# A change to a kernel

A Trainium2 kernel in raw Bass. Each change is traced through the code before it is run; then its result is given, and at the end why.

## The inputs

From the reference program:

~~~python
kernel_name = 'mk_xattn_ffn_d4_seqx_r8_3bca26'
~~~

The reference program's inputs, by name, type and shape:

~~~text
x: float32 [8, 128, 512]
ctx_4096: float32 [8, 128, 512]
mask_1x1xSxS2_ff0: float32 [1, 1, 128, 128]
L0_xattn_Wq: float32 [512, 512]
L0_xattn_Wk: float32 [512, 128]
L0_xattn_Wv: float32 [512, 128]
L0_xattn_Wo: float32 [512, 512]
L0_ffn_c1_w: float32 [16, 512]
L0_ffn_c2_w: float32 [1792, 16]
L0_ffn_w1: float32 [1792, 512]
L0_ffn_w2t: float32 [1792, 512]
L1_xattn_Wq: float32 [1536, 512]
L1_xattn_Wk: float32 [384, 512]
L1_xattn_Wv: float32 [384, 512]
L1_xattn_Wo: float32 [512, 1536]
L1_ffn_W: float32 [512, 512]
L1_ffn_b: float32 [512]
L1_ffn_lora_A: float32 [512, 16]
L1_ffn_lora_B: float32 [16, 512]
L2_xattn_Wq: float32 [4096, 512]
L2_xattn_Wk: float32 [1024, 512]
L2_xattn_Wv: float32 [1024, 512]
L2_xattn_Wo: float32 [512, 4096]
L2_xattn_q_norm_w: float32 [128]
L2_xattn_k_norm_w: float32 [128]
L2_ffn_weight: float32 [512, 512]
L3_ffn_w1: int32 [5504, 64]
L3_ffn_s1: float32 [11008]
L3_ffn_w2: int32 [5504, 64]
L3_ffn_s2: float32 [11008]
L3_ffn_w3: int32 [5504, 64]
L3_ffn_s3: float32 [11008]
~~~

## The kernel

This version passes the check below. Parts that the changes do not touch are left out, as marked.

~~~python
from contextlib import ExitStack
import concourse.bass as bass
from concourse import mybir
F32, F16, BF16, I32 = mybir.dt.float32, mybir.dt.float16, mybir.dt.bfloat16, mybir.dt.int32
ALU, ACT, AX = mybir.AluOpType, mybir.ActivationFunctionType, mybir.AxisListType
P = 128
B = 8
DIM = 512
KT = DIM // P
EPS = 1e-5
WS = 64.0
STAGES, START = 8, 0
class Steps:
    def __init__(self, sem, names):
        self.sem, self.place, self.n = sem, {k: i + 1 for i, k in enumerate(names)}, len(names)
    def count(self, name, turn=0):
        return turn * self.n + self.place[name]
class Banks:
    def __init__(self, K, name, banks, names):
        self.banks, k = banks, len(banks)
        self.slot = {u: i % k for i, u in enumerate(names)}
        self.nth = {u: i // k for i, u in enumerate(names)}
        self.per = [len(range(s, len(names), k)) for s in range(k)]
        self.filled_sems = [K.sem(f"{name}_filled{s}") for s in range(k)]
        self.freed_sems = [K.sem(f"{name}_freed{s}") for s in range(k)]
    def __getitem__(self, use):
        return self.banks[self.slot[use]]
    def filled(self, use):
        return self.filled_sems[self.slot[use]]
    def freed(self, use):
        return self.freed_sems[self.slot[use]]
    def n_free(self, use, turn=0):
        return turn * self.per[self.slot[use]] + self.nth[use] + 1
    def n_filled(self, use, turn=0):
        return turn * self.per[self.slot[use]] + self.nth[use] + 1
    def n_drained(self, use, turn=0):
        return turn * self.per[self.slot[use]] + self.nth[use] + 2
# ... lines 38 to 42 left out
class Kernel:
    def __init__(self, nc, ctx):
        self.nc, self.ctx = nc, ctx
        sb = lambda name, shape, dt: ctx.enter_context(nc.sbuf_tensor(name, shape, dt))
        self.x = sb("x_state", [P, B, DIM], F32)
        self.xn_hi, self.xn_lo = (sb(n, [P, KT, B * P], F16) for n in ("xn_hi", "xn_lo"))
        self.ctx_hi, self.ctx_lo = (sb(n, [P, KT, B * P], F16) for n in ("ctx_hi", "ctx_lo"))
        self.ident = sb("ident", [P, P], F32)
        self.ones = sb("ones", [P, P], F32)
        self.half = sb("half", [P, 32], F32)
        self.minus_one = sb("minus_one", [P, 4], F32)
        self.bank = [ctx.enter_context(nc.psum_tensor(f"bank{i}", [P, 512], F32)) for i in range(8)]
        self.in_use = []
    def sem(self, name):
        self.in_use.append(self.nc.alloc_semaphore(name=name))
        return self.in_use[-1]
# ... lines 59 to 62 left out
def load_and_turn_context(K, x_in, ctx_in):
    nc = K.nc
    with ExitStack() as c:
# ... lines 66 to 68 left out
        uses = list(range(B))
        ring = Banks(K, "cT", K.bank, uses)
        hi_done = Steps(K.sem("ctx_hi_done"), uses)
# ... lines 72 to 111 left out
class LayerNorm:
    def __init__(self, K, name, stack, banks, keep=None, turned=True):
        sb = lambda n, shape, dt: stack.enter_context(K.nc.sbuf_tensor(f"{name}_{n}", shape, dt))
        self.K, self.turned, self.uses = K, turned, list(range(B))
        self.stats, self.mv, self.rstd = sb("stats", [P, B, 6], F32), sb("mv", [P, B, 2], F32), sb("rstd", [P, B], F32)
        self.xn = keep if keep is not None else sb("xn", [P, B, DIM], F32)
        self.ring = Banks(K, f"{name}_b", banks, self.uses) if turned else None
        self.stats_done, self.rstd_done = K.sem(f"{name}_stats"), K.sem(f"{name}_rstd")
        self.xn_done = Steps(K.sem(f"{name}_xn_done"), self.uses)
        self.hi_done = Steps(K.sem(f"{name}_hi"), self.uses)
    def view(self, b):
        return self.ring[b][:, :].rearrange("p (k t) -> p k t", k=KT)
    def normalise(self, dve):
        K = self.K
        for b in range(B):
            dve.bn_stats(self.stats[:, b, :], K.x[:, b, :]).then_inc(self.stats_done, 1)
        for b in range(B):
            dve.wait_ge(self.stats_done, b + 1)
            dve.bn_aggr(self.mv[:, b, :], self.stats[:, b, :]).then_inc(self.stats_done, 1)
        dve.wait_ge(self.rstd_done, 2)
        for b in range(B):
            dve.tensor_scalar(self.xn[:, b, :], K.x[:, b, :], self.mv[:, b, 0:1], self.rstd[:, b:b + 1],
                              ALU.subtract, ALU.mult).then_inc(self.xn_done.sem, 1)
    def roots(self, pool):
# ... lines 136 to 140 left out
        ring = self.ring
        for freed in ring.freed_sems:
# ... lines 143 to 156 left out
    def low(self, dve):
        for b in self.uses:
            dve.wait_ge(self.hi_done.sem, self.hi_done.count(b))
            dve.wait_ge(self.ring.filled(b), self.ring.n_filled(b))
            dve.tensor_tensor(self.K.xn_lo[:, :, b * P:(b + 1) * P], self.view(b),
                              self.K.xn_hi[:, :, b * P:(b + 1) * P], ALU.subtract).then_inc(self.ring.freed(b), 1)
def layer_norm(K, name, keep=None, turned=True):
    with ExitStack() as c:
        norm = LayerNorm(K, name, c, K.bank, keep, turned)
        with K.nc.Block() as block:
# ... lines 167 to 177 left out
                    norm.turn(pe)
            @block.scalar
            def _(act):
# ... lines 181 to 208 stand in the diff
    scale = float(D) ** -0.5
    nt = A.key_tiles * B
    lag_turn, lag_mix, lag_out, lag_add = 1, 2, 3, 4
    heads_of = lambda j: range(j * A.per_unit, (j + 1) * A.per_unit)
    is_turn = lambda g, n: isinstance(g, int) and g == n
    with ExitStack() as c:
        sb = lambda n, shape, dt: c.enter_context(nc.sbuf_tensor(f"{N}_{n}", shape, dt))
        pair = lambda n, shape: (sb(n + "_hi", shape, F16), sb(n + "_lo", shape, F16))
        sem = lambda n: K.sem(f"{N}_{n}")
# ... lines 218 to 227 left out
        wq_p, wk_p = pair("wq", [P, KT, A.blocks * R]), pair("wk", [P, KT, R])
        wv_p, wo_p = pair("wv", [P, KT, A.value_dim]), pair("wo", [R, A.blocks, DIM])
        q_p, k_p, v_p = pair("q", [R, A.blocks, T]), pair("k", [R, nt * P]), pair("v", [P, nt, A.value_dim])
# ... lines 231 to 233 left out
        recip = [sb(f"recip{i}", [P, A.heads], F32) for i in range(4)]
        total = [sb(f"total{i}", [P, A.heads], F32) for i in range(2)]
        pt_p = [pair(f"pt{i}", [P, A.units, 512]) for i in range(2)]
        o_p = pair("o", [R, A.blocks, P])
# ... lines 238 to 255 stand in the diff
        ring, s_bank, pt_bank = take("made", [use for use in banked if use not in prep]), take("s", units), take("pt", units)
        o_bank, y_bank = take("o", list(range(B))), take("y", list(range(B)))
        early_units = range(min(A.units, A.banks["pt"]))
        late_units = range(len(early_units), A.units)
        every_bank = [ring, s_bank, pt_bank, o_bank, y_bank]
        if A.packed:
            ot_bank = take("ot", list(range(B)))
            every_bank.append(ot_bank)
        else:
            w_bank = take("w", prep)
# ... lines 266 to 276 stand in the diff
        normal_done = Steps(sem("normal_done"), units)
        pt_hi = Steps(sem("pt_hi"), units)
        o_hi = Steps(sem("o_hi"), list(range(B)))
        if A.packed:
            lo_done = Steps(sem("lo_done"), prep)
            kb_done = [Steps(sem(f"kb_done{half}"), list(range(B))) for half in range(2)]
# ... lines 283 to 296 stand in the diff
                return []
            return [(g, b)] if b >= 0 else [(g - 1, b + B)]
        def following(g, i):
            if not A.packed or i >= B or i == B - 1 and is_turn(g, G - 1):
# ... lines 301 to 315 left out
        def cols(t, k, b, n=P):
            return t[:, k, b * P:b * P + n]
        def views(use):
            kind = use[0] if isinstance(use, tuple) else use
            i = use[1]
            if use in ("wk", "wv"):
                dst = wk_p if use == "wk" else wv_p
                return [t[:, :, :] for t in dst], home(use)[use][:, 0:KT * R].rearrange("p (k r) -> p k r", k=KT), WS
            if kind == "wq":
                return ([t[:, :, i * R:(i + 1) * R] for t in wq_p],
# ... lines 326 to 331 stand in the diff
            if kind == "v":
                w = A.value_dim
                return ([t[:, per_v * i:per_v * (i + 1), :] for t in v_p],
                        home(use)[use][:, 0:per_v * w].rearrange("p (t w) -> p t w", t=per_v), 1.0 / WS)
            if A.key_tiles == 1:
                return ([t[:, i * 512:(i + 1) * 512] for t in k_p], home(use)[use][0:R, :],
                        wqk[:, 0:1] if A.normed else scale / WS)
# ... lines 339 to 344 stand in the diff
                         nk[:, :, 16 * kv:16 * kv + 16]) for kv in range(2) for r in range(4)]
            dst, nat = {"wq": (wq_p, nq), "wv": (wv_p, nv), "wo": (wo_p, no)}[use]
            return [([p[:, :, :] for p in dst], nat[:, :, :])]
        def o_view(b):
            return o_bank[b][0:R, :].rearrange("p (h q) -> p h q", h=A.blocks)
        def spread_keys(engine, half, g, b):
            if b % 4 == 0:
                engine.wait_ge(ring.freed(("k", b // 4)), ring.n_drained(("k", b // 4), g))
            for t, prev in lagged(g, b, 2):
                engine.wait_ge(s_bank.filled((prev, 1)), s_bank.n_filled((prev, 1), t))
# ... lines 355 to 357 left out
        with nc.Block() as block:
            @block.sync
            def _(sp):
                def load_qkv(g):
                    n = A.blocks * R
                    if A.packed:
                        rows = lambda w: w.rearrange("(k p) n -> p k n", p=P)
# ... lines 365 to 368 left out
                    else:
                        sp.dma_start(nk[:, :], wk[bass.ds(g * R, R), :]).then_inc(qkv_in, 16)
                        sp.dma_start(nv[:, :], wv[bass.ds(g * R, R), :]).then_inc(qkv_in, 16)
                        sp.dma_start(nq[:, :, :], wq[bass.ds(g * n, n), :].rearrange("(h d) n -> d h n", d=R)).then_inc(qkv_in, 16)
                def load_wo(g):
                    n = A.blocks * R
                    if A.packed:
                        sp.dma_start(no[:, 0, :], wo[bass.ds(g * P, P), :]).then_inc(wo_in, 16)
                    else:
                        sp.dma_start(no[:, :, :], wo.rearrange("(m p) c -> p m c", p=P)[:, :, bass.ds(g * n, n)]).then_inc(wo_in, 16)
                load_qkv(0)
                load_wo(0)
                if A.normed:
                    sp.dma_start(mk[:, :], mask[0, 0, :, :]).then_inc(col_in, 16)
                    sp.dma_start(wcol[:, 0:1], qw.rearrange("(d a) -> d a", a=1)).then_inc(col_in, 16)
                    sp.dma_start(wcol[:, 1:2], kw.rearrange("(d a) -> d a", a=1)).then_inc(col_in, 16)
                with sp.Fori(1, G) as g:
                    if A.packed:
                        sp.wait_ge(lo_done.sem, lo_done.count("wv", g - 1))
                        load_qkv(g)
                        sp.wait_ge(lo_done.sem, lo_done.count("wo", g - 1))
                        load_wo(g)
                    else:
                        sp.wait_ge(w_bank.filled(("wq", A.blocks - 1)), w_bank.n_filled(("wq", A.blocks - 1), g - 1))
                        load_qkv(g)
                        sp.wait_ge(w_bank.filled(("wo", A.blocks - 1)), w_bank.n_filled(("wo", A.blocks - 1), g - 1))
                        sp.sem_inc(wo_spent, 1)
                        load_wo(g)
            @block.tensor
            def _(pe):
                for banks in every_bank:
                    for freed in banks.freed_sems:
                        pe.sem_inc(freed, 1)
                def project(out, left, right):
                    for k in range(KT):
                        m = pair_matmul(pe, out, left(k), right(k), k == 0, k == KT - 1)
                    return m
                def weights_ready(g, use):
                    if A.packed:
                        pe.wait_ge(lo_done.sem, lo_done.count(use, g))
                    else:
                        pe.wait_ge(home(use).freed(use), home(use).n_drained(use, g))
                def turned_weight(g, use):
                    kind, i = (use, 0) if use in ("wk", "wv") else use
# ... lines 413 to 425 left out
                def keys(g, use):
# ... lines 427 to 439 left out
                def turned_keys(g, use):
                    pe.wait_ge(ring.freed(("kn", use[1])), ring.n_drained(("kn", use[1]), g))
# ... lines 442 to 444 left out
                def values(g, use):
# ... lines 446 to 453 left out
                def queries(g, use):
                    _, i, h = use
                    weights_ready(g, "wq" if A.packed else ("wq", i))
# ... lines 457 to 478 stand in the diff
                        for done in kb_done:
                            pe.wait_ge(done.sem, done.count(b, g))
                    for j in range(A.units):
                        pe.wait_ge(s_bank.freed((b, j)), s_bank.n_free((b, j), g))
# ... lines 483 to 488 left out
                        else:
                            w = A.key_tiles * P
                            keys = tuple(t[:, b * w:(b + 1) * w] for t in k_p)
                            for n, h in enumerate(heads_of(j)):
                                m = pair_matmul(pe, out[:, n * w:(n + 1) * w], q(h), keys, True, True)
                        m.then_inc(s_bank.filled((b, j)), 1)
                def turn_probs(g, b, units_now):
                    for j in units_now:
# ... lines 497 to 501 left out
                        for n in range(4):
                            t, h = divmod(n, A.per_unit)
                            src = h * A.key_tiles + t
# ... lines 505 to 532 left out
                def project_out(g, b):
                    if b == 0:
                        weights_ready(g, prep[-1])
                    banks = ot_bank if A.packed else o_bank
# ... lines 537 to 542 left out
                def step(g, i):
# ... lines 544 to 551 left out
                    for t, b in lagged(g, i, lag_turn):
                        turn_probs(t, b, late_units)
                    for t, b in lagged(g, i, lag_out):
                        project_out(t, b)
                    for t, use in planned(g, i + 0.5):
# ... lines 557 to 567 stand in the diff
            def _(act):
                def high_of_packed(g, use):
                    if use == "wq":
# ... lines 571 to 577 left out
                    for dst, nat in packed_weight(use):
                        m = act.activation(dst[0], nat, ACT.Copy, scale=WS)
                    m.then_inc(hi_done.sem, 1)
# ... lines 581 to 600 stand in the diff
                        act.activation(pt_p[b % 2][0][:, j, :], pt_bank[(b, j)][:, :], ACT.Copy).then_inc(pt_hi.sem, 1)
                def exponentials(g, i):
                    act.wait_ge(max_done.sem, max_done.count(i, g))
                    for t, b in lagged(g, i, 2):
                        if A.packed:
                            act.wait_ge(pt_bank.filled((b, A.units - 1)), pt_bank.n_filled((b, A.units - 1), t))
                        else:
                            act.wait_ge(normal_done.sem, normal_done.count((b, A.units - 1), t))
                    for j in range(A.units):
                        w = A.key_tiles * P
                        for n, h in enumerate(heads_of(j)):
                            src = masked[i % 2][:, h, :] if A.normed else s_bank[(i, j)][:, n * w:(n + 1) * w]
                            m = act.activation(probs[i % 2][:, j, n * w:(n + 1) * w], src, ACT.Exp,
                                               bias=negmax[i % 2][:, h:h + 1],
                                               accum_out=total[i % 2][:, h:h + 1])
                        if not A.normed:
                            m.then_inc(s_bank.freed((i, j)), 1)
                    if A.normed:
                        m.then_inc(exp_done.sem, 1)
                def step(g, i):
# ... lines 621 to 629 left out
                    for t, b in lagged(g, i, lag_turn):
                        high_of_probs(t, b, late_units)
                    for t, use in planned(g, i + 0.5):
                        high(t, use)
# ... lines 634 to 681 stand in the diff
                    for j in units_now:
                        dve.wait_ge(pt_hi.sem, pt_hi.count((b, j), g))
                        dve.wait_ge(pt_bank.filled((b, j)), pt_bank.n_filled((b, j), g))
                        dve.tensor_tensor(pt_p[b % 2][1][:, j, :], pt_bank[(b, j)][:, :], pt_p[b % 2][0][:, j, :],
                                          ALU.subtract).then_inc(pt_bank.freed((b, j)), 1)
                def maxima(g, i):
                    for t, b in lagged(g, i, 2):
                        if A.normed:
                            dve.wait_ge(exp_done.sem, exp_done.count(b, t))
                        else:
                            dve.wait_ge(s_bank.freed((b, A.units - 1)), s_bank.n_drained((b, A.units - 1), t))
# ... lines 693 to 704 stand in the diff
                        else:
                            m = dve.tensor_reduce(negmax[i % 2][:, j * A.per_unit:(j + 1) * A.per_unit],
                                                  s_bank[(i, j)][:, :].rearrange("p (h n) -> p h n", h=A.per_unit),
                                                  AX.X, ALU.max, negate=True)
                    m.then_inc(max_done.sem, 1)
                def add_to_x(g, i):
                    for t, b in lagged(g, i, lag_add):
                        dve.wait_ge(y_bank.filled(b), y_bank.n_filled(b, t))
                        dve.scalar_tensor_tensor(K.x[:, b, :], y_bank[b][:, :], 1.0 / WS, K.x[:, b, :],
                                                 ALU.mult, ALU.add).then_inc(y_bank.freed(b), 1)
                def step(g, i):
# ... lines 716 to 726 left out
                    for t, b in lagged(g, i, lag_turn):
                        low_of_probs(t, b, early_units)
                    for t, b in following(g, i):
                        spread_keys(dve, 0, t, b)
# ... lines 731 to 742 stand in the diff
                    for t, b in lagged(g, i, lag_mix) if A.packed else []:
                        dve.wait_ge(recip_done.sem, recip_done.count(b, t))
                        dve.wait_ge(o_bank.filled(b), o_bank.n_filled(b, t))
                        by_head = lambda r: r.rearrange("p (h n) -> p h n", h=A.heads)
# ... lines 747 to 749 left out
                    for t, b in lagged(g, i, lag_mix) if not A.packed else []:
                        dve.wait_ge(o_hi.sem, o_hi.count(b, t))
                        dve.wait_ge(o_bank.filled(b), o_bank.n_filled(b, t))
                        dve.tensor_tensor(o_p[1][:, :, :], o_view(b), o_p[0][:, :, :], ALU.subtract).then_inc(o_bank.freed(b), 1)
# ... lines 754 to 766 stand in the diff
                all_turns(dve, step)
# ... lines 768 to 782 stand in the diff
                    if i < B and not A.packed:
                        for t, b in lagged(g, i, 2):
                            pool.wait_ge(pt_bank.filled((b, A.units - 1)), pt_bank.n_filled((b, A.units - 1), t))
                        for j in range(A.units):
                            h0, n = j * A.per_unit, A.per_unit
                            if A.normed:
                                pool.wait_ge(exp_done.sem, exp_done.count(i, g))
                                pool.tensor_tensor(recip[i % 4][:, :], total[i % 2][:, :], K.minus_one[:, :], ALU.pow).then_inc(recip_done.sem, 1)
# ... lines 791 to 797 left out
                if A.packed:
                    pool.memset(spread[:, :, :], 1.0).then_inc(spread_done, 1)
                    pool.wait_ge(spread_done, 1)
                    pool.affine_select(out=spread[:, :, :], in_=spread[:, :, :], compare_op=ALU.is_ge, fill=0.0,
                                       base=0, pattern=[[-16, A.heads], [0, P]], channel_multiplier=1).then_inc(spread_done, 1)
# ... lines 803 to 809 stand in the diff
                    spread_keys(pool, 1, 0, 0)
                all_turns(pool, step)
class Layers:
    def __init__(self, name, hidden):
        self.name, self.hidden = name, hidden
        self.tiles = -(-hidden // P)
        self.last = hidden - (self.tiles - 1) * P
        self.pairs = self.tiles // 2
    def rows(self, f):
        return P if not isinstance(f, int) or f < self.tiles - 1 else self.last
def ffn(K, L, up_p, down_p, gate_p=None, first_of=None):
    nc, N = K.nc, L.name
    HT = B * P // 2
    with ExitStack() as c:
        sb = lambda n, shape, dt: c.enter_context(nc.sbuf_tensor(f"{N}_{n}", shape, dt))
# ... lines 825 to 831 left out
        hi_done, lo_done = per("hi"), per("lo")
        def over_tiles(eng, tile_pair):
            odd = L.tiles % 2
            with eng.Fori(0, 2) as half:
# ... lines 836 to 838 left out
                last = L.pairs - (0 if odd else 1)
# ... lines 840 to 842 left out
        with nc.Block() as block:
            @block.tensor
            def _(pe):
# ... lines 846 to 848 left out
                def tile_pair(half, tiles, first, last):
                    for f, j, turn in tiles:
                        n = L.rows(f)
                        pe.wait_ge(up_bank[j].freed("t"), up_bank[j].n_free("t", turn))
                        for k in range(KT):
                            cols = lambda t: t[:, k, bass.ds(half * HT, HT)]
# ... lines 855 to 858 left out
                        if gate_p:
                            for k in range(KT):
                                cols = lambda t: t[:, k, bass.ds(half * HT, HT)]
# ... lines 862 to 883 left out
            def _(act):
                def tile_pair(half, tiles, first, last):
                    for f, j, turn in tiles:
                        n = L.rows(f)
                        if gate_p:
                            act.wait_ge(up_bank[j].filled("t"), up_bank[j].n_filled("t", turn))
                            act.activation(act_f[j][0:n, :], up_bank[j]["t"][0:n, :], ACT.Silu,
                                                           scale=1.0 / WS).then_inc(up_bank[j].freed("t"), 1)
                        act.wait_ge((side_bank if gate_p else up_bank)[j].freed("t"), (side_bank if gate_p else up_bank)[j].n_drained("t", turn))
                        act.activation(h_hi[j][0:n, :], h[j][0:n, :], ACT.Copy,
                                                         scale=1.0 if gate_p else 1.0 / WS).then_inc(hi_done[j].sem, 1)
# ... lines 895 to 924 left out
def top_of_blocks_ffn(K, c1, c2, w1, w2):
    nc = K.nc
    HID, RANK, BLK = w1.shape[0], c1.shape[0], 32
    L = Layers("f0", HID)
    NT, PART = L.tiles, 448
    PARTS, PB = HID // PART, PART // BLK
    with ExitStack() as c:
        sb = lambda n, shape, dt, cc=c: cc.enter_context(nc.sbuf_tensor(f"f0_{n}", shape, dt))
# ... lines 933 to 935 left out
        before, ident16 = sb("before", [P, P], BF16), sb("ident16", [P, P], BF16)
        n2 = sb("n2", [P, NT, DIM], F32)
        with ExitStack() as cc:
# ... lines 939 to 943 left out
            without_xn = ["c1"] + c2_uses + [("w1", f) for f in range(NT)]
# ... lines 945 to 1038 left out
        s_bank = Banks(K, "f0_s", K.bank[0:4], list(range(PARTS)))
# ... lines 1040 to 1043 left out
        HT = NT // 2
# ... lines 1045 to 1114 left out
        ffn(K, L, w1_p, w2_p, first_of=(mask_t, before))
# ... lines 1116 to 1120 left out
        sb = lambda n, shape, dt: c.enter_context(nc.sbuf_tensor(f"f1_{n}", shape, dt))
# ... lines 1122 to 1129 left out
        ring = Banks(K, "f1_r", K.bank[0:4], ts)
        y_bank = Banks(K, "f1_y", K.bank[4:8], [0, 1, 2, 3])
        norm_xn = LayerNorm(K, "f1_n", c, K.bank[4:8])
        hi_done = Steps(K.sem("f1_hi"), ["b", "bias"] + ts)
# ... lines 1134 to 1227 left out
        sb = lambda n, shape, dt: c.enter_context(nc.sbuf_tensor(f"f2_{n}", shape, dt))
        nw, wq = sb("nw", [P, KT, DIM], F32), sb("wq", [P, KT, DIM], BF16)
        big, whole = sb("big", [P, 2], F32), sb("whole", [P, 2], F32)
        inv, scale, back, out_by = sb("inv", [P, 2], F32), sb("scale", [P, 2], F32), sb("back", [P, 2], F32), sb("out_by", [P, 1], F32)
# ... lines 1232 to 1335 left out
FREQ = P // 2 + 1
PAD = 2 * P - 1
class Spectra:
    def __init__(self, K, stack, ctx_in, tables, banks):
        sb = lambda n, shape: stack.enter_context(K.nc.sbuf_tensor(f"x3_{n}", shape, F32))
        self.ctx_in, self.tables = ctx_in, tables
        self.spec, self.inv = sb("spec", [P, 2, FREQ]), sb("inv", [FREQ, 2, P])
        self.pspec, self.oinv, self.vspec = sb("pspec", [P, 2, P]), sb("oinv", [P, 2, P]), sb("vspec", [P, 2, P])
        self.k_hat, self.v_hat = sb("k_hat", [FREQ, B, 2, DIM]), sb("v_hat", [P, B, 2, DIM])
        self.rows = [t[:, :, :].bitcast(F32).rearrange("p k (b n) -> p (k b) n", n=DIM) for t in (K.xn_hi, K.xn_lo)]
        self.uses = [(b, kind, part) for b in range(B) for kind in "kv" for part in range(2)]
        self.ring = Banks(K, "x3_s", banks, self.uses)
        self.tab, self.rows_in = K.sem("x3_tab"), K.sem("x3_rows_in")
    def load(self, sp):
        rows = self.ctx_in.rearrange("b s d -> s b d")
        for half in range(2):
# ... lines 1352 to 1356 left out
        for freed in self.ring.freed_sems:
# ... lines 1358 to 1360 left out
        for use in self.uses:
# ... lines 1362 to 1367 left out
        for use in self.uses:
# ... lines 1369 to 1380 left out
        sb = lambda n, shape, dt=F32, cc=c: cc.enter_context(nc.sbuf_tensor(f"x3_{n}", shape, dt))
# ... lines 1382 to 1551 left out
def packed_ffn(K, w1, s1, w2, s2, w3, s3):
    nc = K.nc
    GROUP = 64
    HID = w1.shape[0] * 2 * GROUP // DIM
    L = Layers("f3", HID)
    NT, FULL, LAST = L.tiles, L.tiles - 1, L.last
# ... lines 1558 to 1560 left out
        sb = lambda n, shape, dt, cc=c: cc.enter_context(nc.sbuf_tensor(f"f3_{n}", shape, dt))
# ... lines 1562 to 1668 left out
        ffn(K, L, w1_p, w2_p, gate_p=w3_p)
def build(nc, a, out):
    with ExitStack() as ctx:
        K = Kernel(nc, ctx)
# ... lines 1673 to 1696 left out
        K.xn_rows = c.enter_context(K.nc.sbuf_tensor("xn_rows", [P, B, DIM], F32))
# ... lines 1698 to 1736 left out
~~~

## The check

Each version is built for the chip and then run in the instruction-level simulator with its race detector on. The run must end, and the outputs must be finite and agree with the reference within bounds. A version can fail by a data race, a semaphore race, a deadlock, NaN or inf, wrong values, a read of memory that it has not written, or a refusal by the build. The simulator fills memory that was never written with NaN and refuses most reads of bytes that still belong to an earlier tile.

## Change 1, to the kernel above

~~~diff
--- before.py
+++ after.py
@@ -181,28 +181,28 @@
                 if turned:
                     norm.high(act)
 class Attention:
-    def __init__(self, name, groups, heads, dim, blocks, rows, per_unit, key_tiles, value_dim, units, banks, plan):
+    def __init__(self, name, groups, heads, dim, blocks, rows, per_unit, key_tiles, value_dim, units, banks, plan, ahead):
         self.name, self.groups, self.heads, self.dim = name, groups, heads, dim
         self.blocks, self.rows = blocks, rows
         self.per_unit, self.units = per_unit, units
         self.key_tiles, self.value_dim = key_tiles, value_dim
-        self.banks, self.plan = banks, plan
+        self.banks = banks
+        self.plan, self.ahead = plan, ahead
         self.packed = name == "a0"
         self.normed = name == "a2"
-NEXT = 3.5
 A0 = Attention("a0", 4, 8, 16, 1, 128, 4, 1, 32, 2, dict(made=1, s=2, ot=1, pt=2, o=1, y=1), {
-    4: ["wq", "wk", "wv"], 5: [("k", 0)], 6: [("q", 0, 0)], 7: [("v", 0)],
-    0: [("k", 1)], 1: [("q", 0, 1)], 2: [("v", 1)], 2.5: ["wo"]})
+    0: [("k", 1)], 1: [("q", 0, 1)], 2: [("v", 1)], 2.5: ["wo"]}, {
+    4: ["wq", "wk", "wv"], 5: [("k", 0)], 6: [("q", 0, 0)], 7: [("v", 0)]})
 A1 = Attention("a1", 4, 4, 96, 4, 96, 2, 2, 96, 2, dict(made=2, w=1, s=2, pt=1, o=1, y=1), {
+    0: [("k", 3), ("q", 0, 1)], 1: [("q", 1, 1)], 2: [("q", 2, 1), ("q", 3, 1)], 2.5: [("wo", 0)],
+    3: [("v", 2), ("wo", 1), ("v", 3), ("wo", 2), ("k", 1), ("wo", 3)]}, {
     3.5: ["wk"], 4: [("k", 0), "wv", ("k", 2)], 4.5: [("wq", 0)], 5: [("q", 0, 0), ("wq", 1), ("q", 1, 0)],
-    5.5: [("wq", 2)], 6: [("q", 2, 0), ("v", 0)], 6.5: [("wq", 3)], 7: [("v", 1), ("q", 3, 0)],
-    0: [("k", 3), ("q", 0, 1)], 1: [("q", 1, 1)], 2: [("q", 2, 1), ("q", 3, 1)], 2.5: [("wo", 0)],
-    3: [("v", 2), ("wo", 1), ("v", 3), ("wo", 2), ("k", 1), ("wo", 3)]})
+    5.5: [("wq", 2)], 6: [("q", 2, 0), ("v", 0)], 6.5: [("wq", 3)], 7: [("v", 1), ("q", 3, 0)]})
 A2 = Attention("a2", 8, 4, 128, 4, 128, 4, 1, 128, 1, dict(made=3, w=1, s=1, pt=1, o=1, y=1), {
-    3.5: ["wk"], 4: [("kn", 0), "wv"], 4.5: [("wq", 0)], 5: [("kn", 1), ("wq", 1), ("q", 0, 0)], 5.5: [("wq", 2)],
-    6: [("q", 1, 0), ("wq", 3), ("q", 2, 0)], 7: [("k", 0), ("q", 3, 0), ("v", 0), ("ssq", 0)],
-    0: [("q", 0, 1)], 1: [("q", 1, 1)], 2: [("q", 2, 1)], 2.5: [("wo", 0)],
-    3: [("q", 3, 1), ("wo", 1), ("v", 1), ("wo", 2), ("ssq", 1), ("wo", 3), ("k", 1)]})
+    0: [("q", 2), ("qn", 3)], 1: [("q", 3), ("qn", 4)], 2: [("q", 4), ("v", 1), ("qn", 5)], 2.5: [("wo", 0)],
+    3: [("q", 5), ("wo", 1), ("qn", 6), ("wo", 2), ("qn", 7), ("k", 1), ("q", 6), ("wo", 3)], 3.5: [("q", 7)]}, {
+    3.5: ["wk"], 4: [("wq", 0), ("kn", 0), ("wq", 1)], 4.5: [("wq", 2)], 5: [("kn", 1), ("wq", 3), ("qn", 0)],
+    5.5: ["wv"], 6: [("q", 0), ("qn", 1), ("v", 0)], 7: [("q", 1), ("k", 0), ("qn", 2)]})
 def attention(K, A, wq, wk, wv, wo, mask=None, qw=None, kw=None):
     nc, N, G, R, D = K.nc, A.name, A.groups, A.rows, A.dim
     T = B * P
@@ -238,18 +238,16 @@
         if A.normed:
             mk = sb("mask", [P, P], F32)
             masked = [sb(f"masked{i}", [P, A.heads, P], F32) for i in range(2)]
-            square = [sb(f"square{i}", [P, 512], F32) for i in range(A.blocks)]
-            k_ss, k_r = sb("k_ss", [P, B], F32), sb("k_r", [P, B], F32)
-            q_r = sb("q_r", [P, 2, A.heads * 4], F32)
-            kn = sb("kn", [P, B, P], F32)
+            k_ss, k_r, q_ss, q_r = (sb(n, [P, w], F32) for n, w in
+                                    (("k_ss", B), ("k_r", B), ("q_ss", B * A.heads), ("q_r", B * A.heads)))
+            kn, qn = sb("kn", [P, B, P], F32), sb("qn", [P, 2, A.heads, P], F32)
             wcol, wqk = sb("wcol", [P, 2], F32), sb("wqk", [P, 1], F32)
         per_v = 4
-        before_turn = sorted(i for i in A.plan if i >= NEXT)
-        made = [use for i in before_turn + sorted(i for i in A.plan if i < NEXT) for use in A.plan[i]]
+        before_turn = [use for i in sorted(A.ahead) for use in A.ahead[i]]
+        made = before_turn + [use for i in sorted(A.plan) for use in A.plan[i]]
         prep = [use for use in made if use[0] == "w" or use[0] in ("wq", "wo")]
         banked = [use for use in made if not (A.packed and use in prep)]
-        last_of = lambda kinds, half: [use for use in made if use[0] in kinds and (use in before_half) == (half == 0)][-1]
-        before_half = [use for i in before_turn for use in A.plan[i]]
+        last_of = lambda kinds, half: [use for use in made if use[0] in kinds and (use in before_turn) == (half == 0)][-1]
         free_banks = iter(K.bank)
         take = lambda name, uses: Banks(K, f"{N}_{name}", [next(free_banks) for _ in range(A.banks[name])], uses)
         units = [(b, j) for b in range(B) for j in range(A.units)]
@@ -266,11 +264,10 @@
             every_bank.append(w_bank)
         home = lambda use: w_bank if use in prep else ring
         norm = LayerNorm(K, f"{N}_n", c, s_bank.banks + pt_bank.banks + o_bank.banks + y_bank.banks)
-        first_turn = [use for i in before_turn for use in A.plan[i]]
-        without_xn = next(n for n, use in enumerate(first_turn) if use[0] == "q" or use == ("k", 2))
+        without_xn = next(n for n, use in enumerate(before_turn) if use[0] in ("q", "qn") or use == ("k", 2))
         wo_spent = sem("wo_spent")
         qkv_in, wo_in = sem("qkv_in"), sem("wo_in")
-        hi_done = Steps(sem("hi_done"), [u for u in made if u[0] not in ("kn", "ssq")])
+        hi_done = Steps(sem("hi_done"), [u for u in made if u[0] not in ("kn", "qn")])
         exp_done = Steps(sem("exp_done"), list(range(B)))
         max_done = Steps(sem("max_done"), list(range(B)))
         recip_done = Steps(sem("recip_done"), list(range(B)))
@@ -283,14 +280,11 @@
             spread_done = sem("spread_done")
         if A.normed:
             col_in, wqk_done = sem("col_in"), sem("wqk_done")
-            halves = [0, 1]
-            ss_done, ks_done = Steps(sem("ss_done"), halves), Steps(sem("ks_done"), halves)
-            rk_done, rq_done = Steps(sem("rk_done"), halves), Steps(sem("rq_done"), halves)
-            sq_done = Steps(sem("sq_done"), [use for use in made if use[0] == "q"])
+            by_row = [use for use in made if use[0] in ("kn", "qn")]
+            ss_done, mean_done, root_done = (Steps(sem(n), by_row) for n in ("ss_done", "mean_done", "root_done"))
         def planned(g, i):
-            if i >= B or i >= NEXT and is_turn(g, G - 1):
-                return []
-            return [(g if i < NEXT else g + 1, use) for use in A.plan.get(i, [])]
+            ahead = [] if is_turn(g, G - 1) else A.ahead.get(i, [])
+            return [(g, use) for use in A.plan.get(i, [])] + [(g + 1, use) for use in ahead]
         def lagged(g, i, lag):
             b = i - lag
             if b >= B or b < 0 and is_turn(g, 0):
@@ -326,6 +320,9 @@
                         home(use)[use][:, 0:KT * R].rearrange("p (k r) -> p k r", k=KT), WS)
             if kind == "wo":
                 return [t[:, i, :] for t in wo_p], home(use)[use][0:R, :], WS
+            if kind == "q" and A.normed:
+                return ([t[:, :, i * P:(i + 1) * P] for t in q_p],
+                        ring[use][:, :].rearrange("p (h n) -> p h n", h=A.heads), 1.0 / WS)
             if kind == "q":
                 h = use[2]
                 return [t[:, i, h * 512:(h + 1) * 512] for t in q_p], home(use)[use][0:R, :], 1.0 / WS
@@ -339,6 +336,13 @@
             t, h = divmod(i, 2)
             dst = [p[:, :].rearrange("p (b t n) -> p b t n", b=B, t=2)[:, 4 * h:4 * h + 4, t, :] for p in k_p]
             return dst, home(use)[use][0:R, :].rearrange("p (b n) -> p b n", b=4), scale / WS
+        def rows_view(use):
+            i, n = use[1], 4
+            src = ring[use][:, :].rearrange("p (n d) -> p n d", n=n)
+            cut = slice(n * i, n * i + n)
+            if use[0] == "kn":
+                return src, kn[:, cut, :], k_ss[:, cut], k_r[:, cut]
+            return src, qn[:, i % 2, :, :], q_ss[:, cut], q_r[:, cut]
         def packed_weight(use):
             if use == "wk":
                 return [([p[:, :, 64 * kv + 16 * r:64 * kv + 16 * r + 16] for p in wk_p],
@@ -457,22 +461,31 @@
                     return project(home(use)[use][0:R, :],
                                    lambda k: (wq_p[0][:, k, i * R:(i + 1) * R], wq_p[1][:, k, i * R:(i + 1) * R]),
                                    lambda k: (cols(K.xn_hi, k, 4 * h, 512), cols(K.xn_lo, k, 4 * h, 512)))
-                def sum_squares(g, use):
-                    last = ("q", A.blocks - 1, use[1])
-                    pe.wait_ge(sq_done.sem, sq_done.count(last, g))
-                    for i in range(A.blocks):
-                        for n in range(4):
-                            m = pe.matmul(home(use)[use][:, 4 * i + n:4 * i + n + 1], square[i][:, n * P:(n + 1) * P],
-                                          K.ones[:, 0:1], start=True, stop=True)
+                def queries_by_row(g, use):
+                    if use[1] == 0:
+                        for i in range(A.blocks):
+                            weights_ready(g, ("wq", i))
+                    return project(home(use)[use][:, :],
+                                   lambda k: (cols(K.xn_hi, k, use[1]), cols(K.xn_lo, k, use[1])),
+                                   lambda k: (wq_p[0][:, k, :], wq_p[1][:, k, :]))
+                def turned_queries(g, use):
+                    b = use[1]
+                    pe.wait_ge(ring.freed(("qn", b)), ring.n_drained(("qn", b), g))
+                    for h in range(A.heads):
+                        m = pe.transpose(ring[use][:, h * P:(h + 1) * P], qn[:, b % 2, h, :], K.ident[:, :])
                     return m
                 makers = {"w": turned_weight, "wq": turned_weight, "wo": turned_weight, "kn": keys_by_row,
-                          "k": turned_keys if A.normed else keys, "v": values, "q": queries, "ssq": sum_squares}
+                          "k": turned_keys if A.normed else keys, "v": values, "q": turned_queries if A.normed else queries,
+                          "qn": queries_by_row}
                 def make(g, use):
                     if use in banked:
                         pe.wait_ge(home(use).freed(use), home(use).n_free(use, g))
                         makers[use[0]](g, use).then_inc(home(use).filled(use), 1)
                 def scores(g, b):
-                    if b % 4 == 0:
+                    if A.normed:
+                        done = ("k", b // 4) if b % 4 == 0 else ("q", b)
+                        pe.wait_ge(ring.freed(done), ring.n_drained(done, g))
+                    elif b % 4 == 0:
                         done = last_of(("q", "k"), b // 4)
                         pe.wait_ge(ring.freed(done), ring.n_drained(done, g))
                     if A.packed:
@@ -557,11 +570,11 @@
                         make(t, use)
                     for t, b in lagged(g, i, lag_mix):
                         mix_values(t, b)
-                for use in first_turn[:without_xn]:
+                for use in before_turn[:without_xn]:
                     make(0, use)
                 norm.turn(pe)
                 norm.turned_in_place(pe)
-                for use in first_turn[without_xn:]:
+                for use in before_turn[without_xn:]:
                     make(0, use)
                 all_turns(pe, step)
             @block.scalar
@@ -581,20 +594,18 @@
                 def high(g, use):
                     if use not in banked:
                         high_of_packed(g, use)
-                    elif use[0] == "kn":
+                    elif use[0] in ("kn", "qn"):
+                        src, dst, sums, _ = rows_view(use)
                         act.wait_ge(home(use).filled(use), home(use).n_filled(use, g))
                         for n in range(4):
-                            b = 4 * use[1] + n
-                            m = act.activation(kn[:, b, :], home(use)[use][:, n * P:(n + 1) * P], ACT.Square,
-                                               scale=1.0 / WS, accum_out=k_ss[:, b:b + 1])
+                            m = act.activation(dst[:, n, :], src[:, n, :], ACT.Square, scale=1.0 / WS,
+                                               accum_out=sums[:, n:n + 1])
                         m.then_inc(ss_done.sem, 1)
-                    elif use[0] != "ssq":
+                    else:
                         dst, src, factor = views(use)
                         act.wait_ge(home(use).filled(use), home(use).n_filled(use, g))
                         f = ACT.Copy if isinstance(factor, float) else ACT.Identity
                         act.activation(dst[0], src, f, scale=factor).then_inc(hi_done.sem, 1)
-                        if A.normed and use[0] == "q":
-                            act.activation(square[use[1]][:, :], home(use)[use][:, :], ACT.Square, scale=1.0 / WS).then_inc(sq_done.sem, 1)
                 def high_of_probs(g, b, units_now):
                     for j in units_now:
                         act.wait_ge(pt_bank.filled((b, j)), pt_bank.n_filled((b, j), g))
@@ -634,48 +645,46 @@
                     for t, b in lagged(g, i, lag_mix) if not A.packed else []:
                         act.wait_ge(o_bank.filled(b), o_bank.n_filled(b, t))
                         act.activation(o_p[0][:, :, :], o_view(b), ACT.Copy).then_inc(o_hi.sem, 1)
-                for use in first_turn[:without_xn]:
+                for use in before_turn[:without_xn]:
                     high(0, use)
                 norm.high(act)
                 if A.normed:
                     act.wait_ge(wqk_done, 1)
-                for use in first_turn[without_xn:]:
+                for use in before_turn[without_xn:]:
                     high(0, use)
                 all_turns(act, step)
             @block.vector
             def _(dve):
-                def normalise_keys(g, half):
-                    use = ("kn", half)
-                    dve.wait_ge(rk_done.sem, rk_done.count(half, g))
-                    dve.wait_ge(home(use).filled(use), home(use).n_filled(use, g))
-                    for n in range(4):
-                        b = 4 * half + n
-                        m = dve.tensor_scalar(kn[:, b, :], home(use)[use][:, n * P:(n + 1) * P], k_r[:, b:b + 1],
-                                              1.0 / WS, ALU.mult, ALU.mult)
-                    m.then_inc(home(use).freed(use), 1)
+                def normalise(g, use):
+                    src, dst, _, roots = rows_view(use)
+                    dve.wait_ge(root_done.sem, root_done.count(use, g))
+                    dve.wait_ge(ring.filled(use), ring.n_filled(use, g))
+                    dve.tensor_tensor(dst, src, roots.unsqueeze(2).to_broadcast([P, 4, P]), ALU.mult).then_inc(ring.freed(use), 1)
+                def lows(uses):
+                    waiting = []
+                    for g, use in uses:
+                        if use[0] in ("k", "q"):
+                            for g_before, rows in waiting:
+                                normalise(g_before, rows)
+                            waiting = []
+                        low(g, use)
+                        if use[0] in ("kn", "qn"):
+                            waiting.append((g, use))
+                    for g_before, rows in waiting:
+                        normalise(g_before, rows)
                 def low(g, use):
                     if use not in banked:
                         dve.wait_ge(hi_done.sem, hi_done.count(use, g))
                         for dst, nat in packed_weight(use):
                             m = dve.scalar_tensor_tensor(dst[1], nat, WS, dst[0], ALU.mult, ALU.subtract)
                         m.then_inc(lo_done.sem, 1)
-                    elif use[0] == "kn":
-                        half = use[1]
-                        dve.wait_ge(ss_done.sem, ss_done.count(half, g))
-                        dve.tensor_scalar(k_r[:, 4 * half:4 * half + 4], k_ss[:, 4 * half:4 * half + 4], 1.0 / D, EPS,
-                                          ALU.mult, ALU.add).then_inc(ks_done.sem, 1)
-                        if half == 1:
-                            normalise_keys(g, 0)
-                            normalise_keys(g, 1)
-                    elif use[0] == "ssq":
-                        dve.wait_ge(home(use).filled(use), home(use).n_filled(use, g))
-                        dve.tensor_scalar(q_r[:, use[1], :], home(use)[use][:, 0:4 * A.blocks], 1.0 / D, EPS,
-                                          ALU.mult, ALU.add).then_inc(home(use).freed(use), 1)
+                    elif use[0] in ("kn", "qn"):
+                        _, _, sums, roots = rows_view(use)
+                        dve.wait_ge(ss_done.sem, ss_done.count(use, g))
+                        dve.tensor_scalar(roots, sums, 1.0 / D, EPS, ALU.mult, ALU.add).then_inc(mean_done.sem, 1)
                     else:
                         dst, src, factor = views(use)
                         dve.wait_ge(hi_done.sem, hi_done.count(use, g))
-                        if A.normed and use[0] == "q":
-                            dve.wait_ge(sq_done.sem, sq_done.count(use, g))
                         dve.wait_ge(home(use).filled(use), home(use).n_filled(use, g))
                         dve.scalar_tensor_tensor(dst[1], src, factor, dst[0], ALU.mult, ALU.subtract).then_inc(home(use).freed(use), 1)
                 def low_of_probs(g, b, units_now):
@@ -693,12 +702,8 @@
                     for j in range(A.units):
                         dve.wait_ge(s_bank.filled((i, j)), s_bank.n_filled((i, j), g))
                         if A.normed:
-                            if i % 4 == 0:
-                                dve.wait_ge(rq_done.sem, rq_done.count(i // 4, g))
-                            for h in range(A.heads):
-                                r = 4 * h + i % 4
-                                m = dve.scalar_tensor_tensor(masked[i % 2][:, h, :], s_bank[(i, 0)][:, h * P:(h + 1) * P],
-                                                             q_r[:, i // 4, r:r + 1], mk[:, :], ALU.mult, ALU.add)
+                            m = dve.tensor_tensor(masked[i % 2][:, :, :], s_bank[(i, 0)][:, :].rearrange("p (h n) -> p h n", h=A.heads),
+                                                  mk[:, :].unsqueeze(1).to_broadcast([P, A.heads, P]), ALU.add)
                             m.then_inc(s_bank.freed((i, 0)), 1)
                             dve.wait_ge(s_bank.freed((i, 0)), s_bank.n_drained((i, 0), g))
                             m = dve.tensor_reduce(negmax[i % 2][:, :], masked[i % 2][:, :, :], AX.X, ALU.max, negate=True)
@@ -731,12 +736,11 @@
                     if i < B and not A.normed and not A.packed:
                         dve.wait_ge(s_bank.freed((i, A.units - 1)), s_bank.n_drained((i, A.units - 1), g))
                         dve.reciprocal(recip[i % 4][:, :], total[i % 2][:, :]).then_inc(recip_done.sem, 1)
-                    for t, use in planned(g, i):
-                        low(t, use)
-                    for t, b in lagged(g, i, lag_turn):
-                        low_of_probs(t, b, late_units)
-                    for t, use in planned(g, i + 0.5):
-                        low(t, use)
+                    lows(planned(g, i) + ([] if late_units else planned(g, i + 0.5)))
+                    if late_units:
+                        for t, b in lagged(g, i, lag_turn):
+                            low_of_probs(t, b, late_units)
+                        lows(planned(g, i + 0.5))
                     if i < B and A.packed:
                         dve.wait_ge(s_bank.freed((i, A.units - 1)), s_bank.n_drained((i, A.units - 1), g))
                         dve.reciprocal(recip[i % 4][:, :], total[i % 2][:, :]).then_inc(recip_done.sem, 1)
@@ -754,13 +758,11 @@
                 norm.normalise(dve)
                 if A.normed:
                     dve.wait_ge(col_in, 48)
-                    dve.tensor_scalar(wqk[:, :], wcol[:, 0:1], wcol[:, 1:2], scale, ALU.mult, ALU.mult).then_inc(wqk_done, 1)
+                    dve.tensor_scalar(wqk[:, :], wcol[:, 0:1], wcol[:, 1:2], scale / WS, ALU.mult, ALU.mult).then_inc(wqk_done, 1)
                     dve.wait_ge(wqk_done, 1)
-                for use in first_turn[:without_xn]:
-                    low(0, use)
+                lows([(0, use) for use in before_turn[:without_xn]])
                 norm.low(dve)
-                for use in first_turn[without_xn:]:
-                    low(0, use)
+                lows([(0, use) for use in before_turn[without_xn:]])
                 if A.packed:
                     dve.wait_ge(spread_done, 3)
                     spread_keys(dve, 0, 0, 0)
@@ -768,15 +770,10 @@
             @block.gpsimd
             def _(pool):
                 def root(g, use):
-                    half = use[1]
-                    if use[0] == "kn":
-                        r = k_r[:, 4 * half:4 * half + 4]
-                        pool.wait_ge(ks_done.sem, ks_done.count(half, g))
-                        pool.tensor_tensor(r, r, K.half[:, 0:4], ALU.pow).then_inc(rk_done.sem, 1)
-                    if use[0] == "ssq":
-                        r = q_r[:, half, :]
-                        pool.wait_ge(home(use).freed(use), home(use).n_drained(use, g))
-                        pool.tensor_tensor(r, r, K.half[:, 0:4 * A.blocks], ALU.pow).then_inc(rq_done.sem, 1)
+                    if use[0] in ("kn", "qn"):
+                        r = rows_view(use)[3]
+                        pool.wait_ge(mean_done.sem, mean_done.count(use, g))
+                        pool.tensor_tensor(r, r, K.half[:, 0:4], ALU.pow).then_inc(root_done.sem, 1)
                 def step(g, i):
                     for t, b in following(g, i):
                         spread_keys(pool, 1, t, b)
@@ -803,7 +800,7 @@
                     pool.wait_ge(spread_done, 2)
                     pool.affine_select(out=spread[:, :, :], in_=spread[:, :, :], compare_op=ALU.is_ge, fill=0.0,
                                        base=15, pattern=[[16, A.heads], [0, P]], channel_multiplier=-1).then_inc(spread_done, 1)
-                for use in first_turn:
+                for use in before_turn:
                     root(0, use)
                 if A.packed:
                     pool.wait_ge(spread_done, 3)
~~~

### Trace

1. Hunks in order.
 - `Attention` gains `ahead`. `A.plan` keeps the uses of the running group and `A.ahead` those of the next one. The A2 tables are rewritten with `qn` uses and a new order of `wv`.
 - A2 buffers: `square` and the old `q_r` go; `q_ss`, `q_r` [P,32] and `qn` [P,2,4,P] come.
 - `before_turn`, `made`, `last_of` and `without_xn` are rebuilt; `hi_done` leaves out `kn` and `qn`.
 - Semaphores become `ss_done`, `mean_done`, `root_done` over `by_row`; `planned` is rewritten.
 - `views` gets a normed `q`; `rows_view` is new.
 - PE: `queries_by_row`, `turned_queries`, and a new wait in `scores`.
 - ACT: Square covers `qn`; the `square` write is gone.
 - DVE: `normalise`, `lows`, a mask add in `maxima`, and `wqk` divided by WS.
 - Pool: `root` serves `kn` and `qn`.

2. Tables of A0 and A1. Sorting `ahead` then `plan` gives the old `made` order: A1 still runs wk, k0, wv, k2, wq0 and so on, with wq3 as the last of the qkv weights. `planned` returns plan uses with g and ahead uses with g+1; at i=8 and above both lookups are empty, as `i >= B` gave before. In the last turn `ahead` becomes []. Same schedule for a0 and a1.

3. A2 order by hand. `before_turn` = wk, wq0, kn0, wq1, wq2, kn1, wq3, qn0, wv, q0, qn1, v0, q1, k0, qn2. `plan` adds q2, qn3, q3, qn4, q4, v1, qn5, wo0, q5, wo1, qn6, wo2, qn7, k1, q6, wo3, q7. So `prep` = wk, wq0, wq1, wq2, wq3, wv, wo0..wo3, ten uses on the one `w` bank. `without_xn` is 7, the index of qn0. The ring has 22 uses over 3 banks (8, 7 and 7).

4. Ring turnover: can PE wait for a bank that DVE frees only later? In step 3, q5 takes slot 1, qn6 slot 2 (v1 drained in step 2), qn7 slot 0 (qn5 normalised at the end of step 2's `lows`), k1 slot 1 after q5, q6 slot 2 after qn6, q7 slot 0 after qn7. DVE does low q5, the qn6 and qn7 means, then flushes both `normalise` calls before low k1, since `if use[0] in ("k", "q")` flushes first. `late_units` is empty for A2 (one unit, one pt bank), so 3.5 joins the list. No cycle among the printed lines.

5. `qn` has two halves by `i % 2`. qn7 writes half 1 after ACT sees `filled(qn7)`; q5's transposes, which read half 1, precede qn7 on PE, and the Trainium skill states that matmuls start and complete in program order. qn2 over qn0: q0 precedes qn2 likewise. At group change qn0 follows q6. The two halves suffice.

6. Arithmetic. Square uses `scale=1.0 / WS`, so sums are of true values. `normalise` leaves the factor 64 in `kn` and `qn`; k takes `wqk` = scale/WS, q takes `1.0 / WS`. Both factors cancel. Applying the query root before the scores rather than after is equal algebra. No value fault here.

7. Chain ACT Square → `ss_done` → DVE mean → `mean_done` → Pool pow → `root_done` → DVE product, all on one `by_row` order. The products read one PSUM tensor and one SBUF broadcast, which is permitted; the mask add likewise. Space shrinks: `square` was 8 KiB per partition, `qn` is 4 KiB.

8. `scores`: b=0 waits k0, later on DVE than q0; b=1 waits q1, b=2 q2, b=4 k1, which follows q4. DVE is a strict FIFO and each low waits for its high. q_p slices of a group are rewritten only after a `filled` that PE posts after the earlier scores. Closed.

9. Moved weight: `wv` formerly came at 4, before every wq; now it is at 5.5, after wq3 at 5. Which waits rely on wq3 being last? The SP queue does:
`sp.wait_ge(w_bank.filled(("wq", A.blocks - 1)), w_bank.n_filled(("wq", A.blocks - 1), g - 1))`
then `load_qkv(g)`, which contains `sp.dma_start(nv[:, :], wv[bass.ds(g * R, R), :])`. a2 is not packed, so it takes this branch.

10. Numbers. The `w` bank has one slot and per=10. For g=1, wq3 has nth 4, so the wait is `filled >= 5`. In the old order wk, wv, wq0..wq3, wq3 was the sixth fill and covered wv. In the new order wv is the sixth, so value 5 does not cover it. SP loads nk, nv and nq of group 1 as soon as wq3 of group 0 is filled.

11. When is `wv` of group 0 turned? `before_turn[:7]` ends at wq3. PE then runs `norm.turn(pe)` and `turned_in_place`, makes qn0, and only then wv. The body of `turned_weight` is left out, but the weight must be read from natural rows that `load_qkv` brings, and `nv` is the only buffer it fills from the `wv` tensor. PE's reads of `nv` and the DMA's write for group 1 thus have no order between them: PE's fill 6 is not awaited by SP, and `qkv_in` orders only the DMA before a read, for its own count.

12. Could another wait on SP hold the load? Before `load_qkv(1)` SP issues only the first loads and `col_in` loads; the Fori body starts with the wait of 5. The `wo_spent` line comes after the load. Could a wait inside `turned_weight` help? It sits on PE and cannot delay SP. So it does not close.

13. Middle and last trips: for g=4 the wait is 3*10+5=35, and wv of group 3 is fill 36, at step 5.5 after wq3 at 5 with qn0 between. The same overlap occurs up to g=7. In group 0 the whole turn of the normed state lies between, so the new rows would most likely overwrite group 0's rows first, giving wrong values as well.

14. `load_wo` waits for wo3, still the last wo, and `prep[-1]` is wo3, so that side holds. `nk` and `nq` are read before or at wq3 and stay covered.

15. Weighing: the race on `nv` in a2 arises on every schedule, since no chain links PE's wv transposes to SP's next load. Wrong values would follow from it, but the race detector should meet the unordered access pair first. The rest traced sound. The forecast is a data race on `nv`, between the DMA for group 1 and the PE transposes of `wv` for group 0.

Verdict before the run: it fails with a data race (chance of passing: 4 in 100).

### Result

The version failed with a data race.

~~~text
RaceCondition: Single-core race (core 0)
READ(a2_nv) without proper synchronization with prior op WRITE(a2_nv) that updates a2_qkv_in to 80, but this READ only waited on a2_qkv_in >= 48 since its last clear or decrement (57 increments before that are not counted). The prior op is SDMA packets on HWDGE queue of SP (qSPDynamicHW) engines 0,1,2,3,4,5,6,7,8,9,10,11,12,13,14,15 (#51 on engine 0).
Prior Instruction I-10099 :  SP DMACopy out=[dt.float32@a2_nv_set:[[512, 128], [1, 512]], R64[SP_bcreg0_lo:SP_bcreg0_hi]] in=[dt.float32@in_L2_xattn_Wv_set:R[SP_tmp_10096][[512, 128], [1, 512]], R64[SP_bcreg0_lo:SP_bcreg0_hi]] queue=qSPDynamicHW mode=Copy oob_is_err=True cce_op=AluOpType.bypass single_packet=False ant_dge_precooked=True  update:S[a2_qkv_in]+=16
Current Instruction I-10326 :  PE Matmult wait:S[a2_w_freed0]>=6 out=[dt.float32@bank7_set:[[512, 128], [1, 128]]] in=[dt.float32@ident_set:[[128, 128], [1, 128]], dt.float32@a2_nv_set:[[512, 128], [1, 128]]] start_tensor_calc=True stop_tensor_calc=True is_transpose=True tile_size=(128, 128) tile_position=(0, 0) 
~~~

## Trying a fix

Trace steps 9 to 12 found this fault: the DMA to `a2_nv` lifting `a2_qkv_in` to 80 (48 + 32) is the second load of group 1. The PE transpose, whose `a2_w_freed0>=6` marks `wv` as sixth fill, waited only for 48, while SP's `load_qkv(1)` waits only for fill five, `wq3`.

~~~diff
--- before.py
+++ after.py
@@ -394,5 +394,6 @@
                         load_wo(g)
                     else:
-                        sp.wait_ge(w_bank.filled(("wq", A.blocks - 1)), w_bank.n_filled(("wq", A.blocks - 1), g - 1))
+                        last_qkv = prep[-A.blocks - 1]
+                        sp.wait_ge(w_bank.filled(last_qkv), w_bank.n_filled(last_qkv, g - 1))
                         load_qkv(g)
                         sp.wait_ge(w_bank.filled(("wo", A.blocks - 1)), w_bank.n_filled(("wo", A.blocks - 1), g - 1))
~~~

`prep` ends in four `wo` uses, so `prep[-5]` is `wv` in a2 and stays `wq3` in a1. SP then waits for fill 6, which PE posts after all reads of `nk`, `nq` and `nv`. No cycle arises: PE reaches that fill without rows of the next group. The new order of `wv` is kept. What remains is a second fault in the rewritten query path that this race hid; the printed ring, `qn` and root chains show none. Chance of passing: 88 in 100.

The patched version passed the check.

The pass bears out that awaiting `wv` closes the race in the simulator; it settles nothing about a chip. The patch cures the fault, since `prep[-A.blocks - 1]` is `wv` in a2 and still `wq3` in a1, and it keeps the new tables. The forecast's "What remains is a second fault" named only a risk; none showed. Its "after all reads of `nk`, `nq` and `nv`" rests on the left-out body of `turned_weight`.

## Why change 1 failed

The deciding rule comes from the code: a reload must await the last reader of all the rows it overwrites, here the last qkv weight in `prep`. Before the change the a2 order was wk, wv, wq0 to wq3, so the same line waited for 6 and wv was fill 2. A chip could be harmed too: the engines meet only through semaphores, by the Trainium skill's overview, and in the failing version none holds this DMA back until wv is turned, so group 0 can use group 1's value weights.

The trace in hindsight. Step 10 decided it: value 5 for wq3 against fill 6 for wv, recounted and matched by `a2_w_freed0>=6` in the message. Step 11 rested on the left-out body of `turned_weight`; the message settles that a PE transpose reads `a2_nv`, having waited only for 48. Step 13's "most likely overwrite" was a guess about timing; the message does place the group 1 write before group 0's read. Its later groups, such as 35 against 36, are arithmetic that the failing run does not report on. The pass of the patched version, which keeps the new tables, `qn` halves and root chain and alters only the wait, agrees with steps 4 to 8 and 14.

To carry over. When the order of uses on a shared bank is changed, recount every wait that names one use as the last of a group, including waits the diff does not touch, and check that its value still covers every reader of the buffer about to be reloaded.
